# A change to a kernel

A Trainium2 kernel in raw Bass. Each change is traced through the code before it is run; then its result is given, and at the end why.

## The inputs

From the reference program:

~~~python
kernel_name = 'mk_seq_postln_d4_jaxref_r8_9b6edc'
~~~

The reference program's inputs, by name, type and shape:

~~~text
L0_attn_hidden_states: float32 [2, 512, 512]
L0_attn_w_qkv: float32 [768, 512]
L0_attn_b_qkv: float32 [768]
L0_attn_w_dense: float32 [512, 512]
L0_attn_b_dense: float32 [512]
L0_ffn_Wq: float32 [64, 512]
L0_ffn_Wr: float32 [48, 64]
L0_ffn_aux_keys: float32 [128, 64]
L0_ffn_aux_values: float32 [128, 512]
L0_ffn_Wvd: float32 [32, 512]
L0_ffn_Wvu: float32 [512, 32]
L0_ffn_Wu1: float32 [128, 512]
L0_ffn_bu1: float32 [128]
L0_ffn_Wu2: float32 [1, 128]
L0_ffn_bu2: float32 [1]
L0_ffn_gate_w1: float32 []
L0_ffn_gate_bias: float32 []
L0_ffn_log_rel: float32 [128]
L1_attn_Wq: float32 [4096, 512]
L1_attn_Wk: float32 [1024, 512]
L1_attn_Wv: float32 [1024, 512]
L1_attn_Wo: float32 [512, 4096]
L1_ffn_Wg: float32 [1376, 512]
L1_ffn_Wu: float32 [1376, 512]
L1_ffn_Wd: float32 [512, 1376]
L1_ffn_ag: float32 [1376]
L1_ffn_au: float32 [1376]
L1_ffn_ad: float32 [512]
L2_attn_Wq: float32 [512, 512]
L2_attn_bq: float32 [512]
L2_attn_Wk: float32 [512, 512]
L2_attn_bk: float32 [512]
L2_attn_Wv: float32 [512, 512]
L2_attn_bv: float32 [512]
L2_attn_Wo: float32 [512, 512]
L2_attn_bo: float32 [512]
L2_ffn_gate_w: float32 [8, 512]
L2_ffn_base_w: float32 [512, 512]
L2_ffn_base_b: float32 [512]
L2_ffn_lora_A: float32 [8, 16, 512]
L2_ffn_lora_B: float32 [8, 512, 16]
L3_attn_wq: float32 [512, 512]
L3_attn_wk: float32 [512, 128]
L3_attn_wv: float32 [512, 128]
L3_attn_wo: float32 [512, 512]
L3_ffn_w1q: float32 [1376, 128]
L3_ffn_a1: float32 [2, 512]
L3_ffn_b1: float32 [1376, 2]
L3_ffn_w3q: float32 [1376, 128]
L3_ffn_a3: float32 [2, 512]
L3_ffn_b3: float32 [1376, 2]
L3_ffn_w2q: float32 [512, 344]
L3_ffn_a2: float32 [2, 1376]
L3_ffn_b2: float32 [512, 2]
~~~

## The kernel

This version passes the check below. Parts that the changes do not touch are left out, as marked.

~~~python
from contextlib import ExitStack
import numpy as np
import concourse.bass as bass
from concourse import mybir
F32 = mybir.dt.float32
BF16 = mybir.dt.bfloat16
F32R = mybir.dt.float32r
U32 = mybir.dt.uint32
ALU = mybir.AluOpType
ACT = mybir.ActivationFunctionType
AX = mybir.AxisListType
P = 128
NB = 2
T = 512
NT = T // P
D = 512
NC = D // P
EPS = 1e-5
MASKED = -1e30
TAKEN = 1e30
NH, HD = 32, 16
# ... lines 22 to 27 stand in the diff
L1H, L1KV, L1D, GQ = 32, 8, 128, 4
M1 = 11
M3 = 12
class Signal:
    batch = 0
    def __init__(self, sem, name, per=0):
        self.sem, self.name, self.per, self.total = sem, name, per, 0
    def at(self, n):
        return Signal.batch * self.per + n
    def claim(self, n):
        share = Share(self, self.total)
        self.total += n
        return share
class PerBatch:
    def __init__(self, both):
        self.both = both
    def __getitem__(self, key):
        return self.both[(key[0], Signal.batch) + key[1:]]
class Share:
    def __init__(self, whole, before):
        self.whole, self.sem, self.before = whole, whole.sem, before
    def at(self, n):
        return self.before + n
class Steps:
    def __init__(self, eng, sig):
        self.eng, self.sig, self.n = eng, sig, 0
    def done(self, ins):
        self.n += 1
        ins.then_inc(self.sig.sem, 1)
        return self.n
    def wait(self, n=None):
        self.eng.wait_ge(self.sig.sem, self.n if n is None else n)
    def link(self, ins):
        self.done(ins)
        self.wait()
def build(nc, d, out):
    ctx = ExitStack()
# ... lines 65 to 68 left out
    def sb(name, shape, dt=F32, where=None):
        return (where or ctx).enter_context(nc.sbuf_tensor(name, shape, dt))
    with ctx:
# ... lines 72 to 78 left out
        identb = ident_masks_b[:, 0]
        mask_qk = ident_masks_b[:, 1]
        mask_kq = ident_masks_b[:, 2]
        ones = sb("ones", [P, P])
# ... lines 83 to 103 left out
        S_x = [sig("x%d_loaded" % b) for b in range(NB)]
        S_xT = [sig("xT%d_loaded" % b) for b in range(NB)]
# ... lines 106 to 127 left out
        class Tail(Stage):
            def __init__(self, b, y_tile=None, y_done=None, mul=None, add=None, times=1.0,
                         last=False, banks=False, biased=None, after=None, rows=None):
                self.rows, self.eps = rows, EPS if rows is None else EPS / times ** 2
# ... lines 132 to 161 left out
            def slot_free(self, eng, t):
                if t >= 2:
                    eng.wait_ge(self.s_x.sem, self.s_x.at(t - 1))
                elif self.before:
                    eng.wait_ge(self.before.s_x.sem, self.before.s_x.at(NT - 1 + t))
            def mean(self, dve, st, t, y):
                src = S[:, t % 2, :]
                self.slot_free(dve, t)
                if y is not None:
# ... lines 171 to 179 left out
                    if self.rows is not None:
                        row = self.rows[:, NT * self.b + t:NT * self.b + t + 1]
                        st.link(dve.scalar_tensor_tensor(src, y, row, self.XB[:, t, :], ALU.mult, ALU.add))
# ... lines 183 to 266 left out
        KQ = sb("KQ", [P, 48, T], BF16, A16)
# ... lines 268 to 270 left out
        HI = sb("HI", [P, 3, T], BF16, A16)
        MID = sb("MID", [P, 3, T], BF16, A16)
        LOW = sb("LOW", [P, 3, T], BF16, A16)
        REST = sb("REST", [P, 2, T], F32, A16)
        NM = sb("NM", [P, 2, 16], F32, A16)
        NMR = sb("NMR", [P, 16], F32, A16)
        NM3 = sb("NM3", [P, 2, MR * 16], BF16, A16)
        NMT = sb("NMT", [MR * 16, 2, P], BF16, A16)
        RC = sb("RC", [P, NT, 4], F32, A16)
        A16.close()
        r16 = WB[:, 0:4096].rearrange("p (k n) -> p k n", n=T)
        rope_cos, rope_sin = r16[:, 0, :], r16[:, 1, :]
        ROT_A, ROT_B, ROT = r16[:, 2:4, :], r16[:, 4:6, :], r16[:, 6:8, :]
        V_few = WC[:, 2304:3520].rearrange("p (b t n) -> p b t n", b=NB, t=NT)
        V_all = WB[:, 0:4480].rearrange("p (b t n) -> p b t n", b=NB, t=NT)
        AUX = 6
        s16 = {k: sig("a16_" + k) for k in (
            "ones_loaded proj_psum v_psum v_ready pads_ready turned rotated hi_ready rest_ready mid_ready lo_ready "
            "rows0_loaded rows1_loaded rows2_loaded scores_ready max_ready max_step max_parts maxT_psum maxT_ready "
            "max0_loaded max1_loaded scoresT_ready exp_ready probs_ready pv_ready outT_ready out_psum ctx_ready "
            "ctxT_psum ctxT_ready biased").split()}
        class Attention16(Stage):
            def __init__(self, W, Wo, nkv, scale, loaded, cols=None, vbias=None, rope=False, bo=None,
                         bias_loaded=None):
                self.W, self.Wo, self.scale, self.loaded, self.bias_loaded = W, Wo, scale, loaded, bias_loaded
                self.nkv, self.rep, self.wide = nkv, NH // nkv, nkv == NH
                self.cols, self.vbias, self.rope, self.bo = cols, vbias, rope, bo
                self.slots = 24 if self.wide else 32
                self.VA = V_all if self.wide else V_few
                one = [(0, "k", 0), (0, "q", 0), (0, "k", 1), (0, "q", 1), (0, "k", 2), (0, "q", 2), (0, "k", 3),
                       (0, "q", 3)] if self.wide else [(0, "k", 0), (0, "q", 0), (0, "q", 1), (0, "q", 2), (0, "q", 3)]
                self.chunks = one + [(1, kind, i) for _, kind, i in one]
                self.each = len(one)
                self.banks = (0, 1, 2, 3, 4, 5, AUX, 7) if self.wide else (4, AUX, 2, 5, AUX)
                self.begun = 0 if rope else 4 if self.wide else 2
                self.late = {3: 8, 4: 9, 5: 10, 6: 11, 7: 12, 8: 13, 9: 14, 10: 15} if self.wide else \
                    {1: 5, 2: 6, 4: 7, 6: 8, 8: 9}
                self.lag = 1 if self.wide else 3 if rope else 2
                self.out_step = 11 if self.wide else 10
                M, V = len(self.chunks), NB * NT if self.wide else NB
# ... lines 311 to 318 stand in the diff
                    biased=NB * NT if bo is not None else 0)
                self.on = {k: s16[k].claim(n) for k, n in events.items()}
                self.on["taken"] = self.on["turned" if rope else "rest_ready"]
                self.tails = [Tail(b, self.y_tile, banks=True, biased=self.on["biased"] if bo is not None else None)
# ... lines 323 to 331 stand in the diff
                    return self.each * b + 2 * c, self.each * b + 2 * c + 1
                return self.each * b, self.each * b + 1 + c
            def query(self, G, h):
                return (G // 2 % 3 if self.wide else G // 2 % NC) * 8 + G % 2 * 4 + h
            def key(self, G, h):
                return 24 + self.query(G, h) if self.wide else 32 + G
            def bias(self, m, p=slice(0, P)):
                b, kind, i = self.chunks[m]
                n = i if kind == "q" else 4 + i
                return self.cols[p, n:n + 1]
            def bank(self, m):
                return self.banks[m] if m < self.each else AUX
            def project(self, pe, m, c):
                on = self.on
                b, kind, i = self.chunks[m]
                at = P * i + (D if kind == "k" else 0)
                if c == 0 and m >= 6 and self.bank(m) == AUX:
                    pe.wait_ge(*self.aux)
                if c == 0 and m < 8 and self.wide and m in (4, 5):
                    pe.wait_ge(on["v_ready"].sem, on["v_ready"].at(m - 3))
                if c == 0 and m == 7 and self.wide:
                    pe.wait_ge(on["v_ready"].sem, on["v_ready"].at(4))
                if c == 0 and m == 4 and not self.wide:
                    pe.wait_ge(on["taken"].sem, on["taken"].at(2))
                if c == 0 and m == 5 and not self.wide:
                    pe.wait_ge(*self.aux)
                    if self.rope:
                        pe.wait_ge(S_xT[b].sem, 16)
                x = pe.matmul(PS[:, self.bank(m), :], self.W[:, c, at:at + P], XTT[:, b, c, :],
                              start=(c == 0), stop=(c == NC - 1))
                if c == NC - 1:
                    x.then_inc(s16["proj_psum"].sem, 1)
                    if self.bank(m) == AUX:
                        self.aux = on["taken"].sem, on["taken"].at(m + 1)
            def project_v(self, pe, b, t, c):
                on, n = self.on, self.nkv * HD
                at = D + n
                bank = AUX if b else 4 + t if self.wide else 7
                if b and c == 0 and (self.wide or t == 0):
                    pe.wait_ge(*self.aux)
                ps = PS[:, bank, :] if self.wide else PS[:, bank, t * P:(t + 1) * P]
                x = pe.matmul(ps, XTT[:, b, c, t * P:(t + 1) * P], self.W[:, c, at:at + n],
                              start=(c == 0), stop=(c == NC - 1))
                if c == NC - 1 and (self.wide or t == NT - 1):
                    x.then_inc(s16["v_psum"].sem, 1)
                    if bank == AUX:
                        self.aux = on["v_ready"].sem, on["v_ready"].at(NT * b + t + 1 if self.wide else b + 1)
            def scores(self, pe, G, a):
                on, u = self.on, 6 * G + a
                b = 2 * (u % 2)
                if u >= 2:
                    pe.wait_ge(on["max_ready"].sem, on["max_ready"].at(u - 1))
                elif self.wide:
# ... lines 385 to 390 stand in the diff
                    pe.wait_ge(*self.rows(q))
                if a == 3 and G >= 1:
                    pe.wait_ge(on["maxT_ready"].sem, on["maxT_ready"].at(G))
                i, first, last = PASS1[a]
                n = (i + 1) * P
                for j, h in enumerate(range(first, last)):
                    if i == 1:
                        ps = PS[:, b + j // 2, 256 * (j % 2):256 * (j % 2) + n]
                    elif i == 0:
# ... lines 400 to 408 stand in the diff
                pe.wait_ge(on["max_parts"].sem, on["max_parts"].at(G + 1))
                pe.transpose(PS[0:MR * 16, 3, 0:P // 2].bitcast(BF16), NM3[:, G % 2, :], identb[:, :])\
                  .then_inc(s16["maxT_psum"].sem, 1)
            def scoresT(self, pe, s, k):
                on, n = self.on, 10 * s + k
                if n >= 2:
                    pe.wait_ge(on["exp_ready"].sem, on["exp_ready"].at(n - 1))
                elif self.wide:
                    pe.wait_ge(on["taken"].sem, on["taken"].at(n + 5))
                elif n == 0:
                    pe.wait_ge(on["taken"].sem, on["taken"].at(4))
# ... lines 420 to 427 stand in the diff
                elif k < 8:
                    blocks = [(k - 4, 1, 0), (k - 4, 3, 384)]
# ... lines 430 to 437 stand in the diff
                if part == 0 and G == 0:
                    pe.wait_ge(on["pads_ready"].sem, on["pads_ready"].at(2))
                    if self.wide:
                        pe.wait_ge(on["taken"].sem, on["taken"].at(8))
                elif part == 0:
                    pe.wait_ge(on["ctx_ready"].sem, on["ctx_ready"].at(G))
                    if G % 2 == 0:
                        pe.wait_ge(on["ctxT_ready"].sem, on["ctxT_ready"].at(G // 2))
                if part == 0 and G % GROUPS == 0:
                    pe.wait_ge(on["v_ready"].sem, on["v_ready"].at((b + 1) * (NT if self.wide else 1)))
                pe.wait_ge(on["probs_ready"].sem, on["probs_ready"].at(10 * G + (4, 8, 10)[part]))
                for j in ((0,), (1, 3), (2,))[part]:
                    for h in range(4):
                        v = (4 * G + h) % NH // self.rep * 17
                        k, at = ((h, 0), (4 + h, 0), (8 + h // 2, 256 * (h % 2)), (4 + h, 384))[j]
                        x = pe.matmul(PS[32 * h:32 * h + 32, 7, j * P:T], self.VA[:, b, j, v:v + 32],
                                      PB[:, (10 * G + k) % PBS, at:at + T - j * P],
                                      start=(j == 0), stop=(j == 2), tile_position=(0, 32 * h))
                x.then_inc(s16["pv_ready"].sem, 1)
            def back(self, pe, G):
                on = self.on
                pe.wait_ge(on["outT_ready"].sem, on["outT_ready"].at(G + 1))
                for t in range(NT):
                    x = pe.transpose(PS[:, 7, t * P:(t + 1) * P], OT[:, t * P:(t + 1) * P], ident[:, :])
                x.then_inc(s16["out_psum"].sem, 1)
            def ctx_T(self, pe, C, bank):
                on = self.on
                pe.wait_ge(on["ctx_ready"].sem, on["ctx_ready"].at(2 * C + 2))
                for t in range(NT):
                    x = pe.transpose(PS[:, bank, t * P:(t + 1) * P], CTX[:, C % 2, t, :], ident[:, :])
                x.then_inc(s16["ctxT_psum"].sem, 1)
            def out_part(self, pe, b, t, c, bank):
                on = self.on
                pe.wait_ge(on["ctxT_ready"].sem, on["ctxT_ready"].at(NC * b + c + 1))
                return pe.matmul(PS[:, bank, :], XTT[:, b, c, t * P:(t + 1) * P], self.Wo[:, c, :],
                                 start=(c == 0), stop=(c == NC - 1))
            def y_tile(self, pe, t, ps):
                return self.out_part(pe, 1, t, NC - 1, t)
            def aside(self, pe, s, k):
                if self.wide and s == 0 and k < 4:
                    self.project(pe, 7, k)
                first = 1 if self.wide else 6
                if s in self.late and first <= k < first + NC:
                    self.project(pe, self.late[s], k - first)
# ... lines 482 to 577 left out
            def take(self, dve, m):
# ... lines 579 to 582 left out
                if m >= 2:
                    dve.wait_ge(on["lo_ready"].sem, on["lo_ready"].at(m - 1))
                if self.rope:
                    x = dve.tensor_tensor(REST[:, m % 2, :], ROT[:, m % 2, :], HI[:, m % 3, :], ALU.subtract)
                elif self.cols is None:
                    x = dve.tensor_tensor(REST[:, m % 2, :], ps, HI[:, m % 3, :], ALU.subtract)
                else:
                    x = dve.scalar_tensor_tensor(REST[:, m % 2, :], ps, self.bias(m), HI[:, m % 3, :],
                                                 ALU.add, ALU.subtract)
                x.then_inc(s16["rest_ready"].sem, 1)
            def turn(self, dve, m):
# ... lines 594 to 601 left out
                dve.scalar_tensor_tensor(ROT_B[hi, m % 2, :], ps[lo], self.bias(m, lo), rope_sin[lo],
                                         ALU.add, ALU.mult).then_inc(s16["turned"].sem, 1)
            def take_v(self, dve, b, t):
# ... lines 605 to 620 left out
                x.then_inc(s16["v_ready"].sem, 1)
            def maxima(self, dve, G, a):
# ... lines 623 to 637 left out
                x.then_inc(s16["max_ready"].sem, 1)
            def norm(self, dve, st, G):
# ... lines 640 to 646 left out
                dve.tensor_tensor(c, o[:, :, :, 0:HD], RC[:, :, :].unsqueeze(3).to_broadcast([P, NT, 4, HD]),
                                  ALU.mult).then_inc(s16["ctx_ready"].sem, 1)
# ... lines 649 to 712 left out
            def rotate(self, pool, m):
# ... lines 714 to 717 left out
                pool.tensor_tensor(ROT[:, m % 2, :], ROT_A[:, m % 2, :], ROT_B[:, m % 2, :], ALU.add)\
                    .then_inc(s16["rotated"].sem, 1)
            def low(self, pool, m):
                on = self.on
                pool.wait_ge(on["mid_ready"].sem, on["mid_ready"].at(m + 1))
                pool.tensor_tensor(LOW[:, m % 3, :], REST[:, m % 2, :], MID[:, m % 3, :], ALU.subtract)\
                    .then_inc(s16["lo_ready"].sem, 1)
            def split_max(self, pool, G):
# ... lines 726 to 729 left out
                nm, n3 = NM[:, G % 2, :], NM3[:, G % 2, :].rearrange("p (r n) -> p r n", r=MR)
                pool.tensor_copy(n3[:, 0, :], nm).then_inc(s16["max_step"].sem, 1)
                pool.wait_ge(on["max_step"].sem, on["max_step"].at(3 * G + 1))
                pool.tensor_tensor(NMR[:, :], nm, n3[:, 0, :], ALU.subtract).then_inc(s16["max_step"].sem, 1)
                pool.wait_ge(on["max_step"].sem, on["max_step"].at(3 * G + 2))
                pool.tensor_copy(n3[:, 1, :], NMR[:, :]).then_inc(s16["max_step"].sem, 1)
                pool.wait_ge(on["max_step"].sem, on["max_step"].at(3 * G + 3))
                pool.tensor_tensor(n3[:, 2, :], NMR[:, :], n3[:, 1, :], ALU.subtract)\
                    .then_inc(s16["max_parts"].sem, 1)
                pool.wait_ge(on["max_parts"].sem, on["max_parts"].at(G + 1))
            def causal(self, pool, s, k):
# ... lines 741 to 744 left out
                pool.affine_select(blocks, blocks, [[0, count], [1, P]], ALU.is_ge, 0.0, base=0,
                                   channel_multiplier=-1).then_inc(s16["probs_ready"].sem, 1)
            def gpsimd(self, pool):
                on, n, last = self.on, 17 * self.nkv, NB * GROUPS
                va = self.VA.rearrange("p b t n -> p (b t) n")
                pool.memset(va[:, :, n:n + 16], 0.0).then_inc(s16["pads_ready"].sem, 1)
                pool.memset(va[:, :, 0:n].rearrange("p t (h e) -> p t h e", e=17)[:, :, :, HD:HD + 1], 1.0)\
                    .then_inc(s16["pads_ready"].sem, 1)
# ... lines 753 to 771 left out
                for s in range(last):
# ... lines 773 to 787 left out
                    if 2 <= t < 6 and self.bo is not None:
# ... lines 789 to 792 left out
                        pool.tensor_tensor(XBB[:, b, t - 2, :], XBB[:, b, t - 2, :], self.bo, ALU.add)\
                            .then_inc(s16["biased"].sem, 1)
                self.tails[1].gpsimd(pool)
            def high(self, act, m):
# ... lines 797 to 801 left out
                if m >= 3:
                    act.wait_ge(*self.rows(m - 3))
                if self.rope:
                    x = act.copy(HI[:, m % 3, :], ROT[:, m % 2, :])
                elif self.cols is None:
                    x = act.copy(HI[:, m % 3, :], PS[:, self.bank(m), :])
                else:
                    x = act.activation(HI[:, m % 3, :], PS[:, self.bank(m), :], ACT.Identity, bias=self.bias(m))
                x.then_inc(s16["hi_ready"].sem, 1)
            def middle(self, act, m):
                on = self.on
                act.wait_ge(on["rest_ready"].sem, on["rest_ready"].at(m + 1))
                act.copy(MID[:, m % 3, :], REST[:, m % 2, :]).then_inc(s16["mid_ready"].sem, 1)
            def take_max(self, act, G):
                on = self.on
                act.wait_ge(on["maxT_psum"].sem, on["maxT_psum"].at(G + 1))
                if G >= 2:
                    share = on["max%d_loaded" % (G % 2)]
                    act.wait_ge(share.sem, share.at(16 * (G // 2)))
                act.copy(NMT[:, G % 2, :], PS[0:MR * 16, 3, 0:P // 2].bitcast(BF16))\
                   .then_inc(s16["maxT_ready"].sem, 1)
            def exp(self, act, s, k):
# ... lines 824 to 828 left out
                act.activation(PB[:, n % PBS, :], PS[:, 4 + n % 2, :], ACT.Exp, scale=self.scale)\
                   .then_inc(s16["exp_ready"].sem, 1)
            def take_ctx(self, act, C, bank):
# ... lines 832 to 837 left out
                act.copy(XTT[:, b, c, :], PS[:, bank, :]).then_inc(s16["ctxT_ready"].sem, 1)
            def take_out(self, act, G):
                on = self.on
                act.wait_ge(on["pv_ready"].sem, on["pv_ready"].at(3 * G + 3))
                act.copy(OT[:, :], PS[:, 7, :]).then_inc(s16["outT_ready"].sem, 1)
# ... lines 843 to 865 left out
                elif self.wide:
                    self.high(act, 6)
                    self.middle(act, 6)
                for s in range(last):
                    for k in range(10):
                        self.exp(act, s, k)
                        if k == 1 and s >= 3 and s % 2:
                            self.take_ctx(act, (s - 3) // 2, 7)
                        if k == 1 and self.rope and s - 2 in self.late:
                            self.high(act, self.late[s - 2])
                        if k == 1 and not self.rope and s - 1 in self.late:
                            self.middle(act, self.late[s - 1]) if self.wide else self.high(act, self.late[s - 1])
                        if k == 6 and not self.rope and not self.wide and s - 1 in self.late:
                            self.middle(act, self.late[s - 1])
                        if k == 3 and s + 1 < last:
                            self.take_max(act, s + 1)
                        if k == 4 and self.rope and s - 2 in self.late:
                            self.middle(act, self.late[s - 2])
                        if s == 0 and self.wide:
                            if k == 4:
                                self.high(act, 7)
                            if k == 6:
                                self.middle(act, 7)
                        if k == 6 and self.wide and s in self.late:
                            self.high(act, self.late[s])
                        if k == 5 and 0 <= s - self.out_step - 2 < NT:
                            self.tails[0].take(act, s - self.out_step - 2, PS[:, AUX, :])
                        if k == 6 and s:
                            self.take_out(act, s - 1)
                if self.wide:
                    self.tails[0].take(act, NT - 1, PS[:, AUX, :])
                self.take_out(act, last - 1)
                self.take_ctx(act, 2 * NC - 1, AUX)
                for t in range(NT):
                    self.follow_scalar(act, t)
                    self.tails[1].take(act, t, PS[:, self.tails[1].t_bank(t), :])
            def load_max(self, sp, G):
# ... lines 903 to 909 stand in the diff
                b, kind, i = self.chunks[m]
                G = 2 * NC * b + 2 * i
                a = self.query(G, 0) if kind == "q" else self.key(G, 0) if self.wide else 32 + 8 * b
                if self.wide and G >= 6:
# ... lines 914 to 928 stand in the diff
                a = self.query(2 * NC * b + 2 * i, 0) if kind == "q" else \
                    self.key(2 * NC * b + 2 * i, 0) if self.wide else 32 + 8 * b
# ... lines 931 to 941 stand in the diff
                self.load_max(sp, 0)
                if self.rope:
                    self.load_rows(sp, 3)
                self.load_rows(sp, 4)
                if self.wide:
                    self.load_rows(sp, 5)
                for G in range(1, NB * GROUPS):
                    self.load_max(sp, G)
                    if self.wide and G in (2, 3):
                        self.load_rows(sp, 4 + G)
                    if G - self.lag in self.late:
                        self.load_rows(sp, self.late[G - self.lag])
                    if G >= 12:
                        prefetch(sp, G - 12)
        F0 = ExitStack()
        sb("F0_gap", [P, 1024], F32, F0)
        QF = sb("QF", [65, NB, T], F32, F0)
        GEL = sb("GEL", [P, NB, T], F32, F0)
        RKT = sb("RKT", [48, P], F32, F0)
        G = sb("G", [65, 2 * P], F32, F0)
        AVT = sb("AVT", [32, P], F32, F0)
        PT0 = sb("PT0", [P, D], F32, F0)
        MRP = sb("MRP", [P, NB, NT, P], F32, F0)
        M8 = sb("M8", [P, NT, 8], F32, F0)
        EX = sb("EX", [P, NB, NT, P], F32, F0)
        W0T = sb("W0T", [P, NB, T], F32, F0)
        GA = sb("GA", [P, 12, NB * NT], F32, F0)
        F0.close()
        f0 = {k: sig("f0_" + k, n) for k, n in dict(
            q_psum=1, q_ready=1, u_psum=1, gelu_ready=1, rk_psum=1, rk_ready=1, g_psum=1, g_ready=1,
            av_psum=1, av_ready=1, p_psum=1, p_ready=1, r_psum=1, learned_psum=1, logvar_psum=1,
            ones_ready=1, masked_ready=1, exp_ready=1, learned=1, gate_arg=1, gate=1,
            wT_psum=1, wT_ready=1).items()}
        c0 = WC[:, :]
        f0_Wq = c0[:, 0:256].rearrange("p (c n) -> p c n", c=NC)
        f0_Wu1 = c0[:, 256:768].rearrange("p (c n) -> p c n", c=NC)
# ... lines 978 to 985 left out
        class Ffn0(Stage):
            b = 0
            def __init__(self):
                one = Tail(0, self.y_tile, times=2.0, rows=GA[:, 2, :])
                self.tails = [one, Tail(1, self.y_tile, times=2.0, after=one, rows=GA[:, 2, :])]
# ... lines 991 to 1002 left out
            def query(self, pe, b):
                self.products(pe, PS[0:64, 6 + b, :], [(f0_Wq[:, c, :], XTT[:, b, c, :]) for c in range(NC)], "q_psum")
            def uncertain(self, pe, b):
                self.products(pe, PS[:, 6 + b, :], [(f0_Wu1[:, c, :], XTT[:, b, c, :]) for c in range(NC)], "u_psum")
            def begin(self, pe, t):
# ... lines 1008 to 1011 left out
                elif t == 3:
                    pe.wait_ge(f0["rk_ready"].sem, 1)
                    self.query(pe, 0)
# ... lines 1015 to 1019 left out
            def begin_scalar(self, act, t):
# ... lines 1021 to 1033 left out
                elif t == 2:
                    act.wait_ge(f0["p_psum"].sem, 1)
                    act.copy(PT0[:, :], PS[:, 6, :]).then_inc(f0["p_ready"].sem, 1)
                    self.ones(act, 0)
            def ones(self, act, b):
                act.copy(QF[64:65, b, :].rearrange("p (t q) -> p t q", t=NT),
                         ones[64:65, :].unsqueeze(1).to_broadcast([1, NT, P])).then_inc(f0["ones_ready"].sem, 1)
# ... lines 1041 to 1047 left out
            def tensor(self, pe):
# ... lines 1049 to 1054 left out
                self.products(pe, PS[:, 2, 256:256 + NB * NT], [(ones[:, :], LV[:, :])], "logvar_psum")
# ... lines 1056 to 1062 left out
                self.query(pe, 1)
# ... lines 1064 to 1110 left out
            def scalar(self, act):
# ... lines 1112 to 1120 left out
                act.activation(GA[:, 0, 0:1], ones[:, 0:1], ACT.Sigmoid)
                self.take_weights(act, 0)
                self.ones(act, 1)
# ... lines 1124 to 1128 left out
                act.activation(GA[:, 0, 0:1], ones[:, 0:1], ACT.Exp)
# ... lines 1130 to 1200 left out
        s1 = {k: sig("l1_" + k) for k in (
            "a_loaded b_loaded wo_loaded a_hi a_lo b_hi b_lo wo_hi wo_lo proj read rope v_psum v_ready scores negmax "
            "exp recip norm pT_psum pT_hi pT pv oT_hi oT y added sum lower rope_hi v_hi").split()}
# ... lines 1204 to 1211 left out
        class Attention1(Stage):
# ... lines 1213 to 1260 left out
            def scores(self, pe, n, i):
# ... lines 1262 to 1269 left out
                if i < 3:
                    rows, keys = slice((2 - i) * P, (3 - i) * P), slice(0, w)
                    pe.matmul(ps, qH[:, n % 3, rows], kH[:, u % 2, keys], start=True, stop=False)
                    pe.matmul(ps, qH[:, n % 3, rows], kL[:, u % 2, keys], start=False, stop=False)
                    pe.matmul(ps, qL[:, n % 3, rows], kH[:, u % 2, keys], start=False, stop=False)
                else:
                    pe.matmul(ps, qF[:, n % 3, :], kF[:, u % 2, :], start=True, stop=False)
                pe.matmul(ps[:, w - P:w], identb[:, :], mask_qk[:, :], start=False, stop=True)\
# ... lines 1278 to 1357 left out
            def rope(self, dve, p):
# ... lines 1359 to 1361 left out
                if p >= 2:
                    dve.wait_ge(s1["sum"].sem, p - 1)
# ... lines 1364 to 1374 left out
            def rope_low(self, eng, p):
                x, hi, lo = self.high_part(p)
                eng.wait_ge(s1["rope_hi"].sem, p + 1)
                eng.tensor_tensor(lo, x, hi.bitcast(F32), ALU.subtract).then_inc(s1["rope"].sem, 1)
# ... lines 1379 to 1480 left out
            def rope_high(self, act, p):
                x, hi, _ = self.high_part(p)
                act.wait_ge(s1["sum"].sem, p + 1)
# ... lines 1484 to 1552 left out
            def sum(self, pool, p):
                u, j = divmod(p, 5)
                pool.wait_ge(s1["read"].sem, p + 1)
                if j == 0:
                    if u >= 2:
                        pool.wait_ge(s1["scores"].sem, 16 * (u - 1))
                    out, upper = kF[:, u % 2, :], slice(0, T)
                else:
                    n = GQ * u + j - 1
                    if n >= 3:
                        pool.wait_ge(s1["scores"].sem, 4 * (n - 2))
                    out, upper = qF[:, n % 3, :], slice(P, T)
                a, b = RA[:, p % 3, :], RB[:, p % 2, :]
                x = pool.tensor_tensor(out, a[:, 0:P], b[:, 0:P], ALU.add)
                if j == 0:
                    x.then_inc(s1["lower"].sem, 1)
                    pool.wait_ge(s1["lower"].sem, u + 1)
                pool.tensor_tensor(a[:, upper], a[:, upper], b[:, upper], ALU.add).then_inc(s1["sum"].sem, 1)
# ... lines 1571 to 1583 left out
            def gpsimd(self, pool):
                for p in range(3):
                    self.sum(pool, p)
                self.rope_low(pool, 2)
                for n in range(GQ * NU):
# ... lines 1589 to 1600 left out
                    if ahead < 5 * NU:
                        self.sum(pool, ahead)
                    if n == 0:
                        self.x_low(pool, 1)
                    if h == 1 and u + 1 < NU:
                        self.sum(pool, 5 * u + 5)
# ... lines 1607 to 1630 left out
            def first(self, sp):
# ... lines 1632 to 1661 left out
        M = NB * M1
        class Ffn1(Stage):
            b = 0
            def __init__(self):
                one = Tail(0, y_done=(f1["down"], M1), mul=AD)
                self.tails = [one, Tail(1, y_done=(f1["down"], M), mul=AD, after=one)]
            def gate_up(self, pe, m):
# ... lines 1669 to 1673 left out
                for kind, (w, x) in enumerate(((high, XH2), (high, XL2), (low, XH2))):
                    if kind == 2:
                        pe.wait_ge(f1["w_lo"].sem, m + 1)
                    for bank, a in ((m % 2, 0), (2 + m % 2, 512)):
                        for c in range(NC):
                            if m % M1 == 0 and kind == 0 and not a:
                                pe.wait_ge(f1["x_hi"].sem, NC * b + c + 1)
                            if m % M1 == 0 and kind == 1 and not a:
                                pe.wait_ge(f1["x_lo"].sem, NC * b + c + 1)
                            ins = pe.matmul(PS[:, bank, :], w[:, a + c * P:a + (c + 1) * P], x[b][c],
                                            start=(kind == 0 and c == 0), stop=(kind == 2 and c == NC - 1))
                ins.then_inc(f1["gu_psum"].sem, 1)
            def down(self, pe, m):
                high, low = WHs[m][:, 1024:1536], WLs[m][:, 1024:1536]
                pe.wait_ge(f1["h_lo"].sem, m + 1)
                for t in range(NT):
                    if m == M1:
                        pe.wait_ge(self.tails[0].s_t.sem, self.tails[0].s_t.at(t + 1))
                    rows = slice(t * P, (t + 1) * P)
                    for i, (h, w) in enumerate(((HH, high), (HL, high), (HH, low))):
                        x = pe.matmul(PS[:, 4 + t, :], h[:, m % 2, rows], w,
                                      start=(m % M1 == 0 and i == 0), stop=(m % M1 == M1 - 1 and i == 2))
                x.then_inc(f1["down"].sem, 1)
            def tensor(self, pe):
                for m in range(1, M):
# ... lines 1699 to 1709 left out
                self.down(pe, M - 1)
                pe.wait_ge(f1["h"].sem, M)
# ... lines 1712 to 1723 left out
            def scalar(self, act):
                self.high(act, 1)
                act.wait_ge(f1["scales_loaded"].sem, 32)
                for m in range(M):
# ... lines 1728 to 1739 left out
                    if m + 2 < M:
# ... lines 1741 to 1766 left out
            def vector(self, dve, st):
                dve.wait_ge(f1["scales_loaded"].sem, 32)
                one = self.tails[0]
                for m in range(M):
# ... lines 1771 to 1784 left out
            def gpsimd(self, pool):
                for m in range(1, M):
# ... lines 1787 to 1797 left out
            def sync(self, sp):
# ... lines 1799 to 1804 left out
                for m in range(RING, M):
# ... lines 1806 to 1827 left out
        class Ffn2(Stage):
# ... lines 1829 to 1888 left out
            def vector(self, dve, st):
# ... lines 1890 to 1915 left out
                for b in range(NB):
                    rows = slice(b * NT, (b + 1) * NT)
                    dve.tensor_tensor(LO[:, b].rearrange("p t (e r) -> p t e r", e=8),
                                      self.low()[:, rows, 0:P].rearrange("p t (e r) -> p t e r", e=8),
                                      WF[:, 0, rows, :].unsqueeze(3).to_broadcast([P, NT, 8, 16]), ALU.mult)\
# ... lines 1921 to 1951 left out
        class Ffn3(Stage):
# ... lines 1953 to 1956 left out
            def y_tile(self, pe, b, t):
# ... lines 1958 to 1960 left out
                rows = slice(t * P, (t + 1) * P)
                for k in range(3):
# ... lines 1963 to 1966 left out
                    for i, (h, w) in enumerate(((HSH, W2H), (HSH, W2L), (HSL, W2H))):
                        pe.matmul(PS[:, 4 + t % 2, :], h[:, k, rows], w[:, k, :], start=(k == 0 and i == 0), stop=False)
# ... lines 1969 to 2163 left out
        def load0(eng):
            eng.wait_ge(S_w0.sem, 16)
            eng.wait_ge(S_xT[0].sem, 16)
        def bias0(eng):
            eng.wait_ge(S_w0o.sem, 16 * 3)
        def load2(eng):
            eng.wait_ge(S_w2.sem, 16 * 4)
        def bias2(eng):
            eng.wait_ge(S_b2.sem, 16 * 2)
        def load3(eng):
            eng.wait_ge(S_w3.sem, 16 * 3)
        def prefetch0(sp, k):
            if k == 0:
                sp.dma_start(WC[:, 0:2293], d["f0_w"]).then_inc(S_f0.sem, 16)
                sp.wait_ge(a0.on["rest_ready"].sem, a0.on["rest_ready"].at(NB * 5))
                a1.first(sp)
# ... lines 2180 to 2225 left out
        def _(dve):
            dve.memset(ones[:, :], 1.0).then_inc(start.sem, 1)
# ... lines 2228 to 2261 left out
            until(a0)
            sp.dma_start(TAB[:, :, :], d["c_rope1"]).then_inc(s1_tab.sem, 16)
            a1.sync(sp)
            sp.wait_ge(s1["v_psum"].sem, NU)
            sp.wait_ge(s1["a_lo"].sem, NG)
            f1s[0].load(sp, 0)
            sp.wait_ge(s1["b_lo"].sem, NG)
            f1s[0].load(sp, 1)
            until(a1)
            f1s[0].sync(sp)
            until(f1s[0])
            a2.sync(sp, prefetch2)
            until(f2s[-1])
            a3.sync(sp, prefetch3)
            until(a3)
            sp.dma_start(B2[:, :], d["f3_b2"]).then_inc(f3_a2_loaded.sem, 16)
            sp.dma_start(A2[:, :, :], d["f3_a2"]).then_inc(f3_a2_loaded.sem, 16)
            f3s[0].store(sp)
            sp.wait_ge(S_store.sem, 16 * NB * NT)
def chunked(w):
    k = w.shape[0] // P
    return np.ascontiguousarray(w.reshape(k, P, -1).transpose(1, 0, 2))
def heads(w, n, width):
    return w.reshape(n, width, *w.shape[1:])
def tables():
    f = np.float32
    c = {}
    eye = np.eye(P, dtype=f)
    q, k = np.arange(P)[:, None], np.arange(P)[None, :]
    m = np.where(k > q, f(MASKED), f(0))
    c["c_ident_masks"] = np.stack([eye, m, m.T], 1)
    c["c_iota8"] = np.tile(np.arange(8, dtype=f), (P, 1))
    pos = np.arange(T, dtype=f)
    inv = (1.0 / 1000000.0 ** (np.arange(0, HD, 2, dtype=f) / f(HD))).astype(f)
    fr = np.outer(pos, inv).astype(f)
    cos, sin = np.cos(fr), np.sin(fr)
# ... lines 2298 to 2303 stand in the diff
    smooth = (1024 / wl - 1.0) / (4.0 - 1.0)
    smoothed = (1.0 - smooth) / 8.0 * inv + smooth * inv
    medium = (wl <= 1024 / 1.0) & (wl >= 1024 / 4.0)
    inv = np.where(medium, smoothed, scaled).astype(f)
    fr = (pos[:, None] * inv[None, :]).astype(f).T
    cos, sin = np.cos(fr).astype(np.float64), np.sin(fr).astype(np.float64)
    both = np.concatenate([cos, cos], 0)
    swap = np.concatenate([sin, -sin], 0)
    sc = 128.0 ** -0.25
    c["c_rope1"] = np.ascontiguousarray(np.stack([both * sc, swap * sc], 1)).astype(f)
    return c
def layout(i):
    f = np.float32
    a = {}
    x = i["L0_attn_hidden_states"]
    a["x"] = np.ascontiguousarray(x.reshape(NB, NT, P, D).transpose(0, 2, 1, 3))
    a["xT"] = np.ascontiguousarray(x.transpose(0, 2, 1).reshape(NB, NC, P, T).transpose(0, 2, 1, 3))
    def by_dim(w):
        w = w.reshape(-1, 8, HD, *w.shape[1:])
        return np.swapaxes(w, 1, 2).reshape(-1, *w.shape[3:])
    def joined(q, k, v):
        return chunked(np.ascontiguousarray(np.concatenate([by_dim(q), by_dim(k), v]).T)).reshape(P, -1)
    def columns(q, k):
        return by_dim(np.concatenate([q, k])).reshape(-1, P).T
    def split0(w):
        w = w.reshape(8, 6, HD, *w.shape[1:])
        r = w.shape[3:]
        return w[:, 0:4].reshape(512, *r), w[:, 4].reshape(128, *r), w[:, 5].reshape(128, *r)
    a["w0qkv"] = joined(*split0(i["L0_attn_w_qkv"]))
    q, k, v = split0(i["L0_attn_b_qkv"])
    a["c_bcols"] = np.concatenate([columns(q, k), columns(i["L2_attn_bq"], i["L2_attn_bk"])], 1)
    a["b0v"] = v
    a["w0o"] = chunked(i["L0_attn_w_dense"].T).reshape(P, -1)
    a["b0o"] = i["L0_attn_b_dense"]
    def col(n, w):
        r = np.zeros((P, w[0].size), f)
# ... lines 2340 to 2343 left out
    a["f0_w"] = np.concatenate([
# ... lines 2345 to 2349 left out
        bc(i["L0_ffn_gate_w1"]), bc(i["L0_ffn_gate_bias"])], 1).astype(f, copy=False)
# ... lines 2351 to 2353 left out
    for name, w in (("w1a", np.concatenate([q[:, 0:L1D], k, v], 1)), ("w1b", q[:, L1D:])):
        w = w.transpose(0, 2, 1).reshape(L1KV, NC, P, 3 * L1D)
        a[name] = np.ascontiguousarray(w.transpose(0, 2, 1, 3)).reshape(L1KV, P, -1)
    w = i["L1_attn_Wo"].T.reshape(L1KV, GQ, L1D, D)
    a["w1o"] = np.ascontiguousarray(w.transpose(0, 2, 1, 3)).reshape(L1KV, P, -1)
    pad = M1 * P - 1376
    def rows(w):
        return np.concatenate([w, np.zeros((pad,) + w.shape[1:], f)])
    gu = [rows(i[n]).reshape(M1, P, NC, P).transpose(0, 3, 2, 1).reshape(M1, P, 512)
          for n in ("L1_ffn_Wg", "L1_ffn_Wu")]
    dn = rows(np.ascontiguousarray(i["L1_ffn_Wd"].T)).reshape(M1, P, D)
    a["f1_w"] = np.ascontiguousarray(np.concatenate(gu + [dn], 2))
    a["f1_agu"] = np.ascontiguousarray(np.stack([rows(i["L1_ffn_ag"]).reshape(M1, P).T,
                                                 rows(i["L1_ffn_au"]).reshape(M1, P).T], 1))
# ... lines 2368 to 2376 left out
    def inter(w, axis=0):
# ... lines 2378 to 2380 left out
        w = np.concatenate([w, np.zeros((n, 40) + w.shape[2:], f)], 1)
        return np.moveaxis(w.reshape(n * 384, *w.shape[2:]), 0, axis)
    z = np.zeros((2, 1376), f)
    def thrice(w):
        r = np.zeros((3, 32) + w.shape[1:], f)
# ... lines 2386 to 2388 left out
    a["f3_w"] = np.concatenate([
        np.ascontiguousarray(inter(i["L3_ffn_w1q"]).T), np.ascontiguousarray(inter(i["L3_ffn_w3q"]).T),
# ... lines 2391 to 2393 left out
    a2 = np.zeros((P, 12, 32), f)
    a2[:, :, 0:2] = chunked(inter(i["L3_ffn_a2"].T))
    a["f3_a2"] = a2
    b2 = np.zeros((4, 32, D), f)
    b2[:, 0:2] = i["L3_ffn_b2"].T
    a["f3_b2"] = b2.reshape(P, D)
    return {k: np.ascontiguousarray(v) for k, v in a.items()}
def kernel(**inputs):
# ... lines 2402 to 2405 left out
    d = {k: nc.dram_tensor(k, v.shape, mybir.dt.from_np(v.dtype), kind="ExternalInput").ap()
         for k, v in arrays.items()}
    out = nc.dram_tensor("out", (NB, P, NT, D), F32, kind="ExternalOutput").ap()
# ... lines 2409 to 2411 left out
    return np.ascontiguousarray(y.transpose(0, 2, 1, 3)).reshape(NB, T, D)
~~~

## The check

Each version is built for the chip and then run in the instruction-level simulator with its race detector on. The run must end, and the outputs must be finite and agree with the reference within bounds. A version can fail by a data race, a semaphore race, a deadlock, NaN or inf, wrong values, a read of memory that it has not written, or a refusal by the build. The simulator fills memory that was never written with NaN and refuses most reads of bytes that still belong to an earlier tile.

## Change 1, to the kernel above

~~~diff
--- before.py
+++ after.py
@@ -22,6 +22,10 @@
 GROUPS = 8
 SR = 6 * HD
 MR = 3
+PR16 = MR + SR
+WIDE = 5
+CR = -(-P // WIDE)
+KR = PR16 + CR
 SCOLS = 1280
 PBS = 14
 PASS1 = ((3, 0, 2), (0, 0, 4), (3, 2, 4), (2, 0, 2), (2, 2, 4), (1, 0, 4))
@@ -311,8 +315,8 @@
                 events = dict(
                     ones_loaded=16, proj_psum=M, v_psum=V, v_ready=V,
                     pads_ready=2, turned=M if rope else 0, rotated=M if rope else 0, hi_ready=M, rest_ready=M,
-                    mid_ready=M, lo_ready=M, rows0_loaded=96 * len(range(0, M, 3)),
-                    rows1_loaded=96 * len(range(1, M, 3)), rows2_loaded=96 * len(range(2, M, 3)),
+                    mid_ready=M, lo_ready=M, rows0_loaded=self.row_count(0, M), rows1_loaded=self.row_count(1, M),
+                    rows2_loaded=self.row_count(2, M),
                     scores_ready=96, max_ready=96, max_step=48, max_parts=16, maxT_psum=16, maxT_ready=16,
                     max0_loaded=128, max1_loaded=128, scoresT_ready=160, exp_ready=160, probs_ready=160, pv_ready=48,
                     outT_ready=16, out_psum=16, ctx_ready=16, ctxT_psum=8, ctxT_ready=8,
@@ -323,9 +327,14 @@
                               for b in range(NB)]
                 self.b = 0
                 self.aux = None
+            def fresh(self, m):
+                b, kind, i = self.chunks[m]
+                return NC * b + i < 3 if self.wide else b == 0 or kind == "k"
+            def row_count(self, first, end):
+                return sum(16 * (6 + (self.chunks[m][1] == "q") + self.fresh(m)) for m in range(first, end, 3))
             def rows(self, m):
                 share = self.on["rows%d_loaded" % (m % 3)]
-                return share.sem, share.at(96 * (m // 3 + 1))
+                return share.sem, share.at(self.row_count(m % 3, m + 1))
             def row_chunks(self, G):
                 b, c = divmod(G // 2, NC)
                 if self.wide:
@@ -385,6 +394,8 @@
                     pe.wait_ge(on["taken"].sem, on["taken"].at(2 * u + 2))
                 else:
                     pe.wait_ge(on["taken"].sem, on["taken"].at(u + 2))
+                if u == 0:
+                    pe.wait_ge(on["ones_loaded"].sem, on["ones_loaded"].at(16))
                 if a == 0 and G % 2 == 0:
                     k, q = self.row_chunks(G)
                     pe.wait_ge(*self.rows(k))
@@ -400,9 +411,11 @@
                         ps = PS[:, b, P * j:P * j + n]
                     else:
                         ps = PS[:, b + j, 0:n]
-                    pe.matmul(ps, KQ[0:SR, self.query(G, h), i * P:(i + 1) * P],
-                              KQ[0:SR, self.key(G, h), 0:n], start=True, stop=False)
-                    x = pe.matmul(ps[:, n - P:n], identb[:, :], mask_qk[:, :], start=False, stop=True)
+                    if i:
+                        pe.matmul(ps[:, 0:n - P], KQ[0:PR16, self.query(G, h), i * P:(i + 1) * P],
+                                  KQ[0:PR16, self.key(G, h), 0:n - P], start=True, stop=True)
+                    x = pe.matmul(ps[:, n - P:n], KQ[0:KR, self.query(G, h), i * P:(i + 1) * P],
+                                  KQ[0:KR, self.key(G, h), n - P:n], start=True, stop=True)
                 x.then_inc(s16["scores_ready"].sem, 1)
             def max_T(self, pe, G):
                 on = self.on
@@ -420,8 +433,6 @@
                 if k == 0:
                     share = on["max%d_loaded" % (s % 2)]
                     pe.wait_ge(share.sem, share.at(16 * (s // 2 + 1)))
-                if n == 0:
-                    pe.wait_ge(on["ones_loaded"].sem, on["ones_loaded"].at(16))
                 ps = PS[:, 4 + n % 2, :]
                 if k < 4:
                     blocks = [(k, 0, 0)]
@@ -430,8 +441,8 @@
                 else:
                     blocks = [(2 * (k - 8), 2, 0), (2 * (k - 8) + 1, 2, 256)]
                 for h, j, at in blocks:
-                    x = pe.matmul(ps[:, at:at + T - j * P], KQ[0:SR + MR, self.key(s, h), j * P:(j + 1) * P],
-                                  KQ[0:SR + MR, self.query(s, h), j * P:T], start=True, stop=True)
+                    x = pe.matmul(ps[:, at:at + T - j * P], KQ[0:PR16, self.key(s, h), j * P:(j + 1) * P],
+                                  KQ[0:PR16, self.query(s, h), j * P:T], start=True, stop=True)
                 x.then_inc(s16["scoresT_ready"].sem, 1)
             def pv(self, pe, G, part):
                 on, b = self.on, G // GROUPS
@@ -903,7 +914,7 @@
                 on = self.on
                 sp.wait_ge(on["maxT_ready"].sem, on["maxT_ready"].at(G + 1))
                 a = self.query(G, 0)
-                sp.dma_start(KQ[SR:SR + MR, a:a + 4, :], NMT[:, G % 2, :])\
+                sp.dma_start(KQ[0:MR, a:a + 4, :], NMT[:, G % 2, :])\
                   .then_inc(s16["max%d_loaded" % (G % 2)].sem, 16)
             def load_rows(self, sp, m):
                 on = self.on
@@ -914,15 +925,19 @@
                     sp.wait_ge(on["scoresT_ready"].sem, on["scoresT_ready"].at(10 * (G - 4)))
                 elif b and kind == "q":
                     sp.wait_ge(on["scoresT_ready"].sem, on["scoresT_ready"].at(10 * (G - 6)))
+                rows = s16["rows%d_loaded" % (m % 3)]
+                if kind == "q":
+                    sp.dma_start(KQ[0:MR, a:a + 8, :].bitcast(F32), d["c_zero"]).then_inc(rows.sem, 16)
+                if self.fresh(m):
+                    sp.dma_start(KQ[PR16:KR, a:a + 8, :].bitcast(F32), d["c_causal_" + kind]).then_inc(rows.sem, 16)
                 if m >= 2:
                     self.high_rows(sp, m)
-                rows = s16["rows%d_loaded" % (m % 3)]
                 sp.wait_ge(on["mid_ready"].sem, on["mid_ready"].at(m + 1))
                 for r in (4, 5) if kind == "q" else (1, 5):
-                    sp.dma_start(KQ[r:SR:6, a:a + 8, :], MID[:, m % 3, :]).then_inc(rows.sem, 16)
+                    sp.dma_start(KQ[MR + r:PR16:6, a:a + 8, :], MID[:, m % 3, :]).then_inc(rows.sem, 16)
                 sp.wait_ge(on["lo_ready"].sem, on["lo_ready"].at(m + 1))
                 r = 3 if kind == "q" else 0
-                sp.dma_start(KQ[r:SR:6, a:a + 8, :], LOW[:, m % 3, :]).then_inc(rows.sem, 16)
+                sp.dma_start(KQ[MR + r:PR16:6, a:a + 8, :], LOW[:, m % 3, :]).then_inc(rows.sem, 16)
             def high_rows(self, eng, m):
                 on = self.on
                 b, kind, i = self.chunks[m]
@@ -931,11 +946,11 @@
                 rows = s16["rows%d_loaded" % (m % 3)]
                 eng.wait_ge(on["hi_ready"].sem, on["hi_ready"].at(m + 1))
                 for r in (0, 1, 2) if kind == "q" else (2, 3, 4):
-                    eng.dma_start(KQ[r:SR:6, a:a + 8, :], HI[:, m % 3, :]).then_inc(rows.sem, 16)
+                    eng.dma_start(KQ[MR + r:PR16:6, a:a + 8, :], HI[:, m % 3, :]).then_inc(rows.sem, 16)
             def sync(self, sp, prefetch):
                 on = self.on
                 n = 24 if self.wide else 16
-                ones = KQ[SR:SR + MR, self.slots:self.slots + n, :].bitcast(F32)
+                ones = KQ[0:MR, self.slots:self.slots + n, :].bitcast(F32)
                 sp.dma_start(ones, d["c_ones"][:, 0:n * T // 2]).then_inc(s16["ones_loaded"].sem, 16)
                 for m in range(3 if self.rope else 4):
                     self.load_rows(sp, m)
@@ -2298,6 +2313,14 @@
     rows = lambda a, b: np.repeat(np.concatenate([a, b], 1).T, 8, axis=0)
     c["c_rope0"] = np.concatenate([rows(cos, cos), rows(sin, -sin)], 1).astype(f)
     c["c_ones"] = np.full((MR, 24 * T // 2), 0x3F803F80, np.uint32).view(f)
+    c["c_zero"] = np.zeros((MR, 8 * T // 2), f)
+    row, at = np.arange(CR)[:, None], np.arange(P)[None, :]
+    step = 25 * (at % WIDE - WIDE // 2)
+    causal_q = np.where(at // WIDE == row, np.exp2(-step.astype(f)), f(0))
+    causal_k = np.where(at // WIDE == row, -np.exp2(step.astype(f)), np.where(at // WIDE > row, f(-2.0 ** 75), f(0)))
+    for name, w in (("c_causal_q", causal_q), ("c_causal_k", causal_k)):
+        top = (np.tile(w.astype(f), (1, 8 * T // P)).view(np.uint32) >> 16).astype(np.uint16)
+        c[name] = np.ascontiguousarray(top).view(f)
     inv = (1.0 / 500000.0 ** (np.arange(0, L1D, 2, dtype=f) / L1D)).astype(f)
     wl = 2.0 * np.pi / inv
     scaled = np.where(wl > 1024 / 1.0, inv / 8.0, inv)
~~~

### Trace

1. Hunks in order.
 - Constants: PR16 = 3+96 = 99, CR = 26, KR = 125.
 - `events`: rows0/1/2 totals now come from `row_count`.
 - `fresh`, `row_count`, `rows`: new thresholds on the rows semaphores.
 - `scores`: a wait on `ones_loaded` at u == 0. The mask matmul is replaced by causal rows 99:125 of KQ, in PSUM banks 0 to 3.
 - - `scoresT`: the ones wait is removed and rows stay 0:99, now written `0:PR16`.
 - `load_max`: writes KQ rows 0:3.
 - `load_rows`: a zero DMA for q, a causal DMA if fresh, and rows shifted by 3. `high_rows` has the same shift.
 - `sync`: ones go to rows 0:3.
 - `tables`: c_zero, c_causal_q, c_causal_k.

2. Shapes. KR = 125 fits in 128 partitions, and every matmul operand starts at partition 0. `KQ[MR + r:PR16:6]` runs from 3+r in steps of 6 below 99, which gives 16 rows for each r in 0..5, as before. c_zero is [3, 2048] against [3, 8, 256]: 2048 each. c_causal is 26 x 4096 uint16, viewed as 26 x 2048 floats, against [26, 8, 256]. They match. All values are powers of two or 0, so keeping the top 16 bits is exact.

3. Does the causal product mask correctly? Query q is nonzero only in row q//5, with value 2^(-25(q%5-2)).
 - Key in the same group: -2^(25(k%5-q%5)). For k > q that is -2^25 to -2^100, for k = q it is -1, and for k < q it is at most 2^-25 in size.
 - Key in a later group: -2^75 times 2^-50 to 2^50, so -2^25 to -2^125, which is finite in fp32.
 - Key in an earlier group: 0.

 The diagonal is off by -1. These scores feed only the maximum. The exponentials come from `scoresT`, which reads rows 0:99 and is masked by `affine_select`. A shift of at most 1 in the maximum cancels in the normalisation. Values hold.

4. Rows 0:3 in `scores`: q must be zero and k must be written; the ones in k are for `scoresT`. The q zeros are counted in rows(q). `load_max(G)` overwrites q rows 0:3 only after `maxT_ready` G+1, which follows all six score steps of G, and it touches only G's four slots. Ones cover keys 24..47 (wide) or 32..47, and the u == 0 wait on the in-order PE covers the later `scoresT`.

5. Slot reuse by the zero DMA. Wide, G = 6: it waits for scoresT 10*(6-4) = 20, so groups 0 and 1, the old owners of query slots 0..7, are finished. Few, b = 1, i = 0: G = 8 waits for 20, the same owners. The DMA stands after those waits, so the overwrite is ordered.

6. Fresh rows. Wide: NC*b+i < 3 fills the query slot groups 0..2 and the three matching key groups once; nothing else writes rows 99:125 during the stage. Few: queries at b == 0 fill 0..31, keys fill 32..39 and 40..47. Every slot is covered before its first read.

7. PSUM. The off-diagonal and diagonal matmuls write disjoint columns, each with `start=True, stop=True`. The Trainium skill's PSUM page says such a start clears bits, not data, so the earlier columns survive. n-P is 384, 256 or 128, and at i = 0 the first matmul is skipped. Sound.

8. Counts. Chunk 0 is k and fresh: 16*(6+0+1) = 112. Chunk 1 is q and fresh: 128. Issued for chunk 0: 3 high, 2 mid, 1 low, 1 causal = 7 DMAs = 112. Chunk 3 is (0,"q",1) wide or (0,"q",2) few: 3+2+1+1 zero+1 causal = 8, so rows(3) is 112+128 = 240. The totals agree.

9. Can increments of chunk m reach rows(m%3) before the waits on chunk m-3 have been met? Formerly the first DMA of chunk m stood behind `eng.wait_ge(on["hi_ready"].sem, on["hi_ready"].at(m + 1))`, and `high(m)` first does `act.wait_ge(*self.rows(m - 3))`. That chain kept the increments apart. Now the zero and causal DMAs stand ahead of `self.high_rows(sp, m)`, with only the scoresT wait, which does not apply at m = 3.

10. Rope case: `sync` calls `load_rows` 0..2, then `load_max(sp, 0)`, then 3. `load_max(0)` waits for maxT_ready, which follows scores of G = 0, for which PE waited on rows of chunks 0 and 1. So rows0 already stands at 112 when chunk 3 is issued. That path is closed.

11. Non-rope case (the kernel has branches for it, `self.cols is None` and the bias form): `for m in range(3 if self.rope else 4)` calls `load_rows(3)` directly after `load_rows(2)`. The waits between are hi_ready, mid_ready and lo_ready of chunk 2, and none says that chunk 0's DMAs have landed. Chunk 3 is kind q in both layouts, so its zero DMA, and its causal DMA when fresh, increment rows0 at once.
 Chunk 0's LOW DMA may still be in flight. The DMA page says that completion is not FIFO per issuing engine, and that two DMAs in flight sharing a semaphore can let a wait pass early. The threshold of 112 can then be met with 96 from chunk 0 and 16 from chunk 3's zero DMA. Two waits are exposed: `high(3)` on ACT, which then rewrites HI slot 0, and PE's `pe.wait_ge(*self.rows(k))` before the first scores, which then read key rows not yet landed. Nothing printed orders them.

12. Later chunks. Chunks 4 and 5 come after `load_max(0)`. For chunk 5, rows2 belongs to chunk 2, which is not implied by G = 0's scores: wide chunk 2 is (0,"k",1), first waited on by PE at G = 2. So `load_rows(5)`, again a q chunk, may have the same hole, bounded only by `load_rows(4)`'s wait for chunk 4's high part, which orders rows(1) and not rows(2).

13. Weighing. Arithmetic, shapes, slots and counts hold. The fault is on the rows semaphores: the early DMAs of chunk 3 add to a count still awaited for chunk 0 in a non-rope stage. This missing order exists on every schedule, and a detector of ambiguous increments meets it at the wait itself. The possible read of unlanded rows is its consequence and ranks second. The forecast is a semaphore race.

Verdict before the run: it fails with a semaphore race (chance of passing: 13 in 100).

### Result

The version failed with a semaphore race.

~~~text
SemaphoreRace: SP (I-23784) increments semaphore 136:a16_rows0_loaded from 576 to 592 and is not ordered after Activation (I-14731)'s wait for it >= 576, which can be met by SP (I-23761) (incremented it to 480), Activation (I-14712) (incremented it to 496), Activation (I-14713) (incremented it to 512), Activation (I-14714) (incremented it to 528), SP (I-23763) (incremented it to 544), SP (I-23764) (incremented it to 560), SP (I-23766) (incremented it to 576) and also by Activation (I-14712) (incremented it to 496), Activation (I-14713) (incremented it to 512), Activation (I-14714) (incremented it to 528), SP (I-23763) (incremented it to 544), SP (I-23764) (incremented it to 560), SP (I-23766) (incremented it to 576) and this update: on hardware the wait may pass after either.
~~~

## Trying a fix

Step 11 found it. 464 is one 10-chunk rope stage's rows0 share (112 + 128 + 112 + 112), so 576 is chunk 0 of the next stage. `high(3)` on Activation waits there, and SP's 592 is chunk 3's zero DMA. Both early DMAs must follow `mid_ready`; step 12's chunk 5 shares the lines.

~~~diff
--- before.py
+++ after.py
@@ -927,11 +927,11 @@
                     sp.wait_ge(on["scoresT_ready"].sem, on["scoresT_ready"].at(10 * (G - 6)))
                 rows = s16["rows%d_loaded" % (m % 3)]
+                if m >= 2:
+                    self.high_rows(sp, m)
+                sp.wait_ge(on["mid_ready"].sem, on["mid_ready"].at(m + 1))
                 if kind == "q":
                     sp.dma_start(KQ[0:MR, a:a + 8, :].bitcast(F32), d["c_zero"]).then_inc(rows.sem, 16)
                 if self.fresh(m):
                     sp.dma_start(KQ[PR16:KR, a:a + 8, :].bitcast(F32), d["c_causal_" + kind]).then_inc(rows.sem, 16)
-                if m >= 2:
-                    self.high_rows(sp, m)
-                sp.wait_ge(on["mid_ready"].sem, on["mid_ready"].at(m + 1))
                 for r in (4, 5) if kind == "q" else (1, 5):
                     sp.dma_start(KQ[MR + r:PR16:6, a:a + 8, :], MID[:, m % 3, :]).then_inc(rows.sem, 16)
~~~

`mid_ready` of chunk m follows `high(m)` on Activation, which has passed `rows(m - 3)`. The zero and causal increments therefore come after that wait and after the increments it counted, so the tensor engine's waits are safe too. Each chunk still issues the same number of DMAs, the slot waits still stand first, and no new wait can deadlock. The remaining risk is a fault later in the run, in the wide stage or the values, that the stop hid. Chance of passing: 86 in 100.

The patched version passed the check.

The pass confirms that the two DMAs' place was the fault. The patch cures it and adds more order than needed: "must follow `mid_ready`" is too strong, since from chunk 3 on the `hi_ready` wait in `high_rows` is enough. It gives up issuing both DMAs ahead of the computed parts. Chunk 5 goes through the same lines, so no other place needs mending. The patched version was not run on a chip.

## Why change 1 failed

For a wait for at least a count, an increment that the wait did not count is safe when it is ordered after the wait or after the increments that the wait counted. The message shows an increment ordered after neither. The DMA page of the Trainium skill agrees: completion is not FIFO, and DMAs in flight on one semaphore can let a wait pass early. Before the change, every DMA of chunk 3 stood behind the `hi_ready` wait, which only `high(3)` can meet.

On a chip ACT could then overwrite HI while chunk 0's DMA reads it, or PE could read rows not yet landed (not run).

The trace in hindsight. Steps 9 and 11 decided it, and the message confirms their pair of wait and increment.

One detail of step 12 is false: chunk 5's early DMAs are not bounded only by the wait for chunk 4's high part. `load_rows(4)` also waits for `mid_ready` and `lo_ready` of chunk 4 before `load_rows(5)` is called. The forecast does not rest on it.

Step 10 holds: chunk 3's increments there come after those of chunk 0 that the wait counts, which is enough. Step 11's PE read is likely but not named by the message. Step 12's chunk 5 is not named either, and stays open in the print: where ACT passes `high(5)`'s wait rests on left-out lines. The patched version puts the `hi_ready` wait before chunk 5's DMAs too.

To carry over. When a DMA that increments a reused semaphore is added to a load routine, check for each earlier wait on that semaphore that the new increment is ordered after the wait, or after the increments that the wait counts, in each stage variant's call order.
